# A change to a kernel

A Trainium2 kernel in raw Bass. Each change is traced through the code before it is run; then its result is given, and at the end why.

## The inputs

From the reference program:

~~~python
kernel_name = 'mk_lm_tower_d1_tok_ids1024_r4_0fcf2e'
~~~

The reference program's inputs, by name, type and shape:

~~~text
x: int32 [8, 512]
L0_tok_emb: float32 [8000, 256]
L0_attn_Wk: float32 [256, 1024]
L0_attn_Wv: float32 [256, 1024]
L0_attn_Wo: float32 [1024, 256]
L0_attn_gate: float32 [16, 2]
L0_attn_freqs: float32 [16, 64]
L0_ffn_w1: float32 [1024, 256]
L0_ffn_conv_w: float32 [1024, 1, 3]
L0_ffn_conv_b: float32 [1024]
L0_ffn_w2: float32 [256, 1024]
~~~

## The kernel

This version passes the check below. Parts that the changes do not touch are left out, as marked.

~~~python
from contextlib import ExitStack
import numpy as np
import concourse.bass as bass
from concourse import mybir
F32 = mybir.dt.float32
F16 = mybir.dt.float16
I32 = mybir.dt.int32
U32 = mybir.dt.uint32
ALU = mybir.AluOpType
ACT = mybir.ActivationFunctionType
AX = mybir.AxisListType
P = 128
SEQS, T, D, C = 8, 512, 256, 1024
VOCAB = 8000
TT = T // P
CT = C // P
DT = D // P
ROWS = SEQS * TT
GROUPS = 4
GC = CT // GROUPS
ROUND = 1.5 * 2.0**23
UNIT = 64.0
ROUND_UNIT = ROUND * UNIT
TURN = 2.0 * np.pi
PHASE = 10.0
KEY_SCALE = float(np.float32(PHASE * UNIT / TURN))
SIN_SCALE = float(np.nextafter(np.float32(TURN / UNIT), np.float32(0)))
TURN_HI = np.floor(TURN * 2**12) / 2**12
TURN_LO = float(np.float32(TURN - TURN_HI))
INV_TURN = float(np.float32(1 / TURN))
PI_DOWN = float(np.nextafter(np.float32(np.pi), np.float32(0)))
HALF_PI = float(np.float32(np.pi / 2))
Q16 = 1536.0
LN_EPS = 1e-5
QUANT_EPS = 1e-5
KEYS = 3
def key_buffer(j):
    return j % KEYS
def key_before(j):
    return max(i for i in range(j - CT, j) if i % CT % KEYS == j % KEYS)
UP = {3: (0, 1, 2), 4: (3, 4, 5), 5: (6, 7, None)}
def up_tiles(j, ffn):
    return UP.get(j, (None,) * 3) if ffn else (None,) * 3
def upto(b, j, per=CT):
    return b * per + (j + 1)
def wait_for(eng, sem, count):
    if isinstance(count, int) and count <= 0:
        return
    eng.wait_ge(sem, count)
def build(nc, tokens, emb, w_key, w_value, w_out, small, w_up, w_down, shape_consts, out):
    with ExitStack() as ctx:
        def sb(name, shape, dt=F32):
            return ctx.enter_context(nc.sbuf_tensor(name, shape, dt))
        def ps(name, shape, dt=F32):
            return ctx.enter_context(nc.psum_tensor(name, shape, dt))
        def sem(name):
            return ctx.enter_context(nc.semaphore(name))
        idx = sb("idx", [P, ROWS], I32)
        h = sb("h", [P, ROWS * D])
        inv_sqrt = sb("inv_sqrt", [P, TT])
        smalls = sb("smalls", [P, CT * 7])
        freq = smalls[:, 0:CT]
        gate = smalls[:, CT:3 * CT].rearrange("p (c g) -> p c g", g=2)
        taps_in = smalls[:, 3 * CT:6 * CT]
        bias = smalls[:, 6 * CT:7 * CT]
        taps = sb("taps", [P, CT * 3])
# ... lines 67 to 69 left out
        up_w = sb("up_w", [P, DT, C], F16)
        down_w = sb("down_w", [P, CT, D], F16)
        ident = sb("ident", [P, P])
        ident16 = sb("ident16", [P, P], F16)
        minus_ident = sb("minus_ident", [P, P])
        minus_ident16 = sb("minus_ident16", [P, P], F16)
        ones = sb("ones", [P, P])
        ones16 = sb("ones16", [P, 1], F16)
        minus_q16 = sb("minus_q16", [1, P], F16)
        down_colsum = sb("down_colsum", [1, D], F16)
        half_pi = sb("half_pi", [P, 1])
        c_eps = sb("c_eps", [P, TT])
        c_minus_half = sb("c_minus_half", [P, TT])
# ... lines 83 to 93 left out
        h2 = sb("h2", [P, TT, D])
# ... lines 95 to 100 left out
        mem = [sb(f"mem{i}", [P, 4, T + 2]) for i in range(2)]
        rot = [sb(f"rot{i}", [P, 4, T]) for i in range(2)]
        att = [sb(f"att{i}", [P, T]) for i in range(2)]
        hid = sb("hid", [P, CT, T])
        hid_q = [sb(f"hid_q{i}", [P, C], F16) for i in range(2)]
        hid_qt = [sb(f"hid_qt{i}", [P, CT, P], F16) for i in range(2)]
        amax = sb("amax", [P, TT])
        x_unscale = sb("x_unscale", [P, TT])
        x_scale = sb("x_scale", [P, TT])
        hmax = sb("hmax", [P, TT])
        h_unscale = sb("h_unscale", [P, TT])
        h_scale = sb("h_scale", [P, TT])
        out_scale = sb("out_scale", [P, TT])
        abs_sum = sb("abs_sum", [P, 2])
        w_mean = sb("w_mean", [P, 2])
        w_scale = sb("w_scale", [P, 2])
        key_stage = prod[0][:, :, :].rearrange("p a t -> p (a t)")
        value_stage = prod[1][:, :, :].rearrange("p a t -> p (a t)")
        mem_flat = [m[:, :, :].rearrange("p a t -> p (a t)") for m in mem]
        up_stage = mem_flat[0][:, 0:DT * C]
        down_stage = mem_flat[1][:, 0:CT * D]
        pos_row = h2[:, 0:2, :].rearrange("p a d -> p (a d)")
        angles = [rotor[:, g * GC:(g + 1) * GC, 0, :] for g in range(GROUPS)]
        turns = [hid[:, g * GC:(g + 1) * GC, :] for g in range(GROUPS)]
        uv_ps = ps("uv_ps", [P, 2 * T])
        u_ps, v_ps = uv_ps[:, 0:T], uv_ps[:, T:2 * T]
        o_ps = ps("o_ps", [P, TT, D])
        turn_ps = ps("turn_ps", [P, 2 * T])
        hp = [ps(f"hp{i}", [P, T]) for i in range(2)]
# ... lines 130 to 132 left out
        def buffer(p, i, buffers):
            return buffers[i % 2 if isinstance(p, int) and p == SEQS - 1 else 0]
        idx_in, key_in, value_in, out_w_in = sem("idx_in"), sem("key_in"), sem("value_in"), sem("out_w_in")
# ... lines 136 to 138 left out
        consts_set, idents_cleared, idents_set = sem("consts_set"), sem("idents_cleared"), sem("idents_set")
# ... lines 140 to 143 left out
        abs_summed, abs_total, w_step, ternary, colsum_ready, colsum_set = (
            sem("abs_summed"), sem("abs_total"), sem("w_step"), sem("ternary"), sem("colsum_ready"), sem("colsum_set"))
# ... lines 146 to 148 left out
            sem("x_ready"), sem("xt_ready"), sem("x_hi"), sem("x_rest"), sem("x_lo"))
        u_ready, v_ready, round_ready, frac_ready = sem("u_ready"), sem("v_ready"), sem("round_ready"), sem("frac_ready")
        whole_ready = sem("whole_ready")
        abs_ready, trig_ready, prod_ready = sem("abs_ready"), sem("trig_ready"), sem("prod_ready")
        scanned, filled, post_ready, pair_ready, att_ready, out_done = (
            sem("scanned"), sem("filled"), sem("post_ready"), sem("pair_ready"), sem("att_ready"), sem("out_done"))
        h2_ready, stats2_ready, norm2_ready, rstd2_step = (
            sem("h2_ready"), sem("stats2_ready"), sem("norm2_ready"), sem("rstd2_step"))
        x2_ready, quant_step, xq_ready, xqt_ready, xq_hi, xq_rest, xq_lo = (
            sem("x2_ready"), sem("quant_step"), sem("xq_ready"), sem("xqt_ready"), sem("xq_hi"), sem("xq_rest"),
            sem("xq_lo"))
        up_ready, mid_ready, left_ready, conv_ready, hid_ready = (
            sem("up_ready"), sem("mid_ready"), sem("left_ready"), sem("conv_ready"), sem("hid_ready"))
        ht_ready, hscale_step, outscale_ready, hq_ready, qt_ready, qt_copied, down_ready, y_ready = (
            sem("ht_ready"), sem("hscale_step"), sem("outscale_ready"), sem("hq_ready"), sem("qt_ready"),
            sem("qt_copied"), sem("down_ready"), sem("y_ready"))
        out_bank, last_pair, last_turned = sem("out_bank"), sem("last_pair"), sem("last_turned")
        stored = sem("stored")
        def h_tile(b, i, n=1):
            return h[:, bass.ds((b * TT + i) * D, n * D)]
        block = ctx.enter_context(nc.Block())
        @block.sync
        def _(sp):
            sp.dma_start(idx[:, :], tokens).then_inc(idx_in, 16)
            sp.dma_start(smalls[:, :], small).then_inc(small_in, 16)
            encoding = shape_consts[:, 0:TT * D]
            sp.dma_start(h_tile(0, 0, TT), encoding).then_inc(encoded[0], 16)
            sp.dma_start(up_stage, w_up).then_inc(up_in, 16)
            sp.dma_start(h_tile(1, 0, TT), encoding).then_inc(encoded[1], 16)
            sp.wait_ge(gathered[0], 16 * TT)
            sp.dma_start(down_stage, w_down).then_inc(down_in, 16)
            sp.dma_start(key_stage, w_key).then_inc(key_in, 16)
            sp.dma_start(h[:, 2 * TT * D:].rearrange("p (b x) -> p b x", b=SEQS - 2),
                         encoding.rearrange("p (b x) -> p b x", b=1).broadcast_to([P, SEQS - 2, TT * D])
                         ).then_inc(encoded[2], 16)
            sp.dma_start(value_stage, w_value).then_inc(value_in, 16)
            sp.dma_start(inv_sqrt[:, :], shape_consts[:, TT * D:]).then_inc(out_w_in, 16)
            sp.dma_start(out_w[:, :, :].rearrange("p c d -> p (c d)"), w_out).then_inc(out_w_in, 16)
            def store(b):
                wait_for(sp, y_ready, upto(b, TT - 1, TT))
                sp.dma_start(out[:, bass.ds(b * TT * D, TT * D)], h_tile(b, 0, TT)).then_inc(stored, 16)
            with sp.Fori(0, SEQS) as b:
                store(b)
            sp.wait_ge(stored, 16 * SEQS)
        @block.gpsimd
        def _(pool):
            pool.memset(ident[:, :], 0.0).then_inc(idents_cleared, 1)
            pool.memset(ident16[:, :], 0.0).then_inc(idents_cleared, 1)
            pool.memset(minus_ident[:, :], 0.0).then_inc(idents_cleared, 1)
            pool.memset(minus_ident16[:, :], 0.0).then_inc(idents_cleared, 1)
            pool.iota(hid[:, CT - 1, :].bitcast(I32), pattern=[[1, T]], base=0, channel_multiplier=0).then_inc(pos_set, 1)
            def gather(b):
                part = min(b, 2)
                if b <= 2:
                    pool.wait_ge(encoded[part], 16)
                for i in range(b * TT, (b + 1) * TT):
                    pool.indirect_dma_start(
                        out=h[:, i * D:(i + 1) * D], out_offset=None, in_=emb,
                        in_offset=bass.IndirectOffsetOnAxis(ap=idx[:, i:i + 1].bitcast(U32), axis=0),
                        bounds_check=VOCAB - 1, oob_is_err=True, compute_op=ALU.add).then_inc(gathered[part], 16)
            def rsqrt(norm, rstd, step, base):
                shifted, result = rstd[:, 0, :], rstd[:, 1, :]
                pool.tensor_tensor(shifted, norm[:, :, 1], c_eps[:, :], ALU.add).then_inc(step, 1)
                wait_for(pool, step, base + 1)
                pool.tensor_tensor(result, shifted, c_minus_half[:, :], ALU.pow).then_inc(step, 1)
            def scales(norm, rstd, offset, step, base):
                rsqrt(norm, rstd, step, base)
                minus_mean, result = offset[:, 0, :], offset[:, 1, :]
                pool.tensor_tensor(minus_mean, norm[:, :, 0], c_minus_one[:, :], ALU.mult).then_inc(step, 1)
                wait_for(pool, step, base + 3)
                pool.tensor_tensor(result, minus_mean, rstd[:, 1, :], ALU.mult).then_inc(step, 1)
            def norm1_scales(b):
                wait_for(pool, norm1_ready, b + 1)
                wait_for(pool, x_ready, b)
                scales(norm1, rstd1, offset1, rstd1_step, b * 4)
            def norm2_scales(p):
                wait_for(pool, norm2_ready, p + 1)
                scales(norm2, rstd2, offset2, rstd2_step, p * 4)
# ... lines 227 to 236 left out
            def fill(b, j):
                wait_for(pool, scanned, upto(b, j))
                m, q = mem[j % 2], prod[j % 2]
                pool.tensor_tensor(m[:, :, 1:T + 1:2], m[:, :, 0:T:2], q[:, :, 0:T:2], ALU.add).then_inc(filled, 1)
            def add_parts(b, j):
                wait_for(pool, post_ready, upto(b, j))
                r = rot[j % 2]
                pool.tensor_tensor(r[:, 0:2, :], r[:, 0:2, :], r[:, 2:4, :], ALU.add).then_inc(pair_ready, 1)
                wait_for(pool, pair_ready, upto(b, j))
                wait_for(pool, out_done, upto(b, j - 2))
                pool.tensor_tensor(att[j % 2][:, :], r[:, 0, :], r[:, 1, :], ALU.add).then_inc(att_ready, 1)
            def sequence(b, ffn, more):
                for j in range(CT):
                    if ffn and j == 0:
                        add_parts(b - 1, CT - 1)
                    fill(b, j)
                    if ffn and j == 1:
                        norm2_scales(b - 1)
                    if more and j == 1:
                        norm1_scales(b + 1)
                    if j > 0:
                        add_parts(b, j - 1)
# ... lines 259 to 264 left out
        def _(act):
# ... lines 266 to 270 left out
            for g in range(GROUPS):
# ... lines 272 to 274 left out
                act.wait_ge(angle_ready, g + 1)
                act.activation(turns[g], angles[g], ACT.Copy, scale=INV_TURN, bias=ROUND).then_inc(turns_rounded, 1)
                act.wait_ge(turns_rounded, g + 1)
                act.activation(turns[g], turns[g], ACT.Copy, bias=-ROUND).then_inc(turns_ready, 1)
            act.wait_ge(key_in, 16)
            act.activation(key_w[:, 0, :, :].rearrange("p k c -> p (k c)"), key_stage, ACT.Copy,
                           scale=KEY_SCALE).then_inc(key_hi, 1)
            def turns_again(g):
                act.wait_ge(angle_step, 2 * (g + 1))
                act.activation(turns[g], angles[g], ACT.Copy, scale=INV_TURN, bias=ROUND).then_inc(turns_rounded, 1)
                act.wait_ge(turns_rounded, GROUPS + g + 1)
                act.activation(turns[g], turns[g], ACT.Copy, bias=-ROUND).then_inc(turns_ready, 1)
            act.wait_ge(zeros_set, 1)
            def rotor_trig(g):
                act.wait_ge(angle_step, 2 * GROUPS + 2 * (g + 1))
                act.activation(turns[g], angles[g], ACT.Abs).then_inc(rotor_abs, 1)
                act.activation(rotor[:, g * GC:(g + 1) * GC, 1, :], angles[g], ACT.Sin).then_inc(rotor_abs, 1)
                act.wait_ge(rotor_abs, 2 * g + 2)
                act.activation(angles[g], turns[g], ACT.Sin, bias=half_pi[:, :], scale=-1.0).then_inc(rotor_ready, 1)
            def normalise(b):
                for i in range(TT):
                    x = act.activation(x_norm[:, i, :], h_tile(b, i), ACT.Identity, scale=rstd1[:, 1, i:i + 1],
                                       bias=offset1[:, 1, i:i + 1])
                x.then_inc(x_ready, 1)
            def split_high(b, k):
                wait_for(act, xt_ready, upto(b, k, DT))
                if k == 0:
                    wait_for(act, v_ready, upto(b, -1))
                act.activation(x_parts[:, 0, k, :], uv_ps[:, k * T:(k + 1) * T], ACT.Copy).then_inc(x_hi, 1)
            def split_low(b, k):
                wait_for(act, x_rest, upto(b, k, DT))
                act.activation(x_parts[:, 1, k, :], uv_ps[:, k * T:(k + 1) * T], ACT.Copy).then_inc(x_lo, 1)
            def normalise2(p):
                wait_for(act, rstd2_step, (p + 1) * 4)
                for i in range(TT):
                    x = act.activation(x_norm[:, i, :], h2[:, i, :], ACT.Identity, scale=rstd2[:, 1, i:i + 1],
                                       bias=offset2[:, 1, i:i + 1])
                x.then_inc(x2_ready, 1)
            def round_x(p):
                wait_for(act, quant_step, p * 4 + 3)
                for i in range(TT):
                    x = act.activation(x_norm[:, i, :], x_norm[:, i, :], ACT.Copy, scale=x_scale[:, i:i + 1], bias=ROUND)
                x.then_inc(quant_step, 1)
            def split_xq_high(p):
                wait_for(act, xqt_ready, p + 1)
                act.activation(xq_parts[:, 0, :, :].rearrange("p k t -> p (k t)"), turn_ps[:, :], ACT.Copy).then_inc(xq_hi, 1)
            def split_xq_low(p):
                wait_for(act, xq_rest, p + 1)
                act.activation(xq_parts[:, 1, :, :].rearrange("p k t -> p (k t)"), turn_ps[:, :], ACT.Copy).then_inc(xq_lo, 1)
            def round_phase(b, j):
                wait_for(act, u_ready, upto(b, j))
                wait_for(act, frac_ready, upto(b, j - 1))
                act.activation(whole[:, :], u_ps[:, :], ACT.Copy, bias=ROUND_UNIT).then_inc(round_ready, 1)
                wait_for(act, round_ready, upto(b, j))
                act.activation(whole[:, :], whole[:, :], ACT.Copy, bias=-ROUND_UNIT).then_inc(whole_ready, 1)
            def trig(b, j):
                k = key[key_buffer(j)]
                wait_for(act, post_ready, upto(b, key_before(j)))
                wait_for(act, frac_ready, upto(b, j))
                act.activation(k[:, 0, 1:T + 1], u_ps[:, :], ACT.Abs).then_inc(abs_ready, 1)
                act.activation(k[:, 1, 1:T + 1], u_ps[:, :], ACT.Sin, scale=SIN_SCALE)
                wait_for(act, abs_ready, upto(b, j))
                act.activation(k[:, 0, 1:T + 1], k[:, 0, 1:T + 1], ACT.Sin, bias=half_pi[:, :],
                               scale=-SIN_SCALE).then_inc(trig_ready, 1)
            def conv_mid(p, i):
                wait_for(act, up_ready, upto(p, i))
                act.activation(hid[:, i, :], hp[i % 2][:, :], ACT.Copy, scale=taps[:, 3 * i + 1:3 * i + 2]).then_inc(mid_ready, 1)
            def silu(p, i):
                wait_for(act, conv_ready, upto(p, i))
                act.activation(hid[:, i, :], hid[:, i, :], ACT.Silu, bias=bias[:, i:i + 1]).then_inc(hid_ready, 1)
            def quantise(p, i):
                wait_for(act, hscale_step, upto(p, i, TT) * 3)
                if i >= 2:
                    wait_for(act, qt_ready, upto(p, i - 2, TT))
                act.activation(hid_q[i % 2][:, :], buffer(p, i, turned_hid), ACT.Copy, bias=Q16,
                               scale=h_scale[:, i:i + 1]).then_inc(hq_ready, 1)
            def copy_qt(p, i):
                wait_for(act, qt_ready, upto(p, i, TT))
                if i >= 2:
                    wait_for(act, down_ready, upto(p, i - 2, TT))
                act.activation(hid_qt[i % 2][:, :, :].rearrange("p c t -> p (c t)"), buffer(p, i, qt_ps),
                               ACT.Copy).then_inc(qt_copied, 1)
            def sequence(b, ffn, more):
                p = b - 1
                for j in range(CT):
                    first, second, third = up_tiles(j, ffn)
                    before_third = up_tiles(j - 1, ffn)[2]
                    next_first = up_tiles(j + 1, ffn)[0]
                    if ffn and j == 6:
                        copy_qt(p, 0)
                        quantise(p, 1)
                    if more and j == 3:
                        wait_for(act, rstd1_step, (b + 2) * 4)
                    if j < CT - 1:
                        round_phase(b, j + 1)
                        if ffn and j == 2:
                            round_x(p)
                        if before_third is not None:
                            silu(p, before_third)
                        if second is not None:
                            conv_mid(p, second)
                        if first is not None:
                            silu(p, first)
                        trig(b, j + 1)
                        if ffn and j == 2:
                            split_xq_high(p)
                            split_xq_low(p)
                    elif more:
                        split_high(b + 1, 0)
                        if ffn:
                            copy_qt(p, 2)
                        split_low(b + 1, 0)
                        split_high(b + 1, 1)
                        split_low(b + 1, 1)
                        if ffn:
                            quantise(p, 3)
                        round_phase(b + 1, 0)
                        if ffn:
                            copy_qt(p, 3)
                        trig(b + 1, 0)
                    else:
                        copy_qt(p, 2)
                        quantise(p, 3)
                        copy_qt(p, 3)
                    if third is not None:
                        conv_mid(p, third)
                    if second is not None:
                        silu(p, second)
                    if not ffn and j in (0, 2, 4):
                        rotor_trig(j // 2 + 1)
                    if more and j == 3:
                        normalise(b + 1)
                    if ffn and j == 1:
                        normalise2(p)
                    if next_first is not None:
                        conv_mid(p, next_first)
                    if ffn and j == 5:
                        quantise(p, 0)
                    if ffn and j == 6:
                        copy_qt(p, 1)
                        quantise(p, 2)
# ... lines 416 to 424 left out
            act.activation(value_w[:, 0, :, :].rearrange("p k c -> p (k c)"), value_stage, ACT.Copy,
                           scale=UNIT).then_inc(value_hi, 1)
            turns_again(2)
            turns_again(3)
            rotor_trig(0)
            round_phase(0, 0)
            trig(0, 0)
            act.wait_ge(colsum_ready, 1)
            act.activation(down_colsum[:, :], hp[1][0:1, 0:D], ACT.Copy).then_inc(colsum_set, 1)
            sequence(0, False, True)
            with act.Fori(1, SEQS - 1) as b:
                sequence(b, True, True)
            sequence(SEQS - 1, True, False)
            last = SEQS - 1
            normalise2(last)
            round_x(last)
            for k in range(DT):
                act.wait_ge(last_turned, k + 1)
                act.activation(xq_parts[:, 0, k, :], turn_ps[:, k * T:(k + 1) * T], ACT.Copy).then_inc(xq_hi, 1)
            for i in range(CT):
                conv_mid(last, i)
# ... lines 446 to 451 left out
                copy_qt(last, i - 1)
            copy_qt(last, TT - 1)
        @block.tensor
        def _(pe):
            pe.wait_ge(zeros_set, 1)
            pe.wait_ge(abs_summed, 2)
            pe.matmul(hp[0][:, 0:2], ones[:, :], abs_sum[:, :], start=True, stop=True).then_inc(abs_total, 1)
            pe.wait_ge(idents_set, 4)
            def turn_half(dest, k):
                for i in range(TT):
                    tr = pe.matmul(dest[:, k * T + i * P:k * T + (i + 1) * P], x_norm[:, i, k * P:(k + 1) * P],
                                   ident[:, :], is_transpose=True, start=i == 0, stop=False, skip_group_check=True)
                return tr
            def take_off(dest, parts, k):
                return pe.matmul(dest[:, k * T:(k + 1) * T], minus_ident16[:, :], parts[:, 0, k, :], start=False,
                                 stop=True, skip_group_check=True)
            def turn_tokens(b, k):
                if k == 0:
                    wait_for(pe, x_ready, b + 1)
                    wait_for(pe, trig_ready, upto(b, -1))
                else:
                    wait_for(pe, prod_ready, upto(b, -1))
                turn_half(uv_ps, k).then_inc(xt_ready, 1)
            def take_off_high(b, k):
                wait_for(pe, x_hi, upto(b, k, DT))
                take_off(uv_ps, x_parts, k).then_inc(x_rest, 1)
            def project(ps_tile, weights, j, signal, more=False):
                n = 0
                for w, x in ((0, 0), (1, 0), (0, 1)):
                    for k in range(DT):
                        mm = pe.matmul(ps_tile[:, :], weights[:, w, k, j * P:(j + 1) * P], x_parts[:, x, k, :],
                                       start=n == 0, stop=n == 3 * DT - 1 and not more,
                                       skip_group_check=more)
                        n += 1
                mm.then_inc(signal, 1)
            def project_key(b, j):
                if j == 0:
                    wait_for(pe, x_lo, upto(b, -1, DT) + DT)
                wait_for(pe, trig_ready, upto(b, j - 1))
                project(u_ps, key_w, j, u_ready, more=True)
            def project_value(b, j):
                wait_for(pe, prod_ready, upto(b, j - 1))
                project(v_ps, value_w, j, v_ready)
            def drop_turns(b, j):
                wait_for(pe, whole_ready, upto(b, j))
                pe.matmul(u_ps[:, :], minus_ident[:, :], whole[:, :], start=False, stop=True,
                          skip_group_check=True).then_inc(frac_ready, 1)
            def project_out(b, j):
                wait_for(pe, att_ready, upto(b, j))
                if j == 0:
                    wait_for(pe, h2_ready, b)
                for i in range(TT):
                    mm = pe.matmul(o_ps[:, i, :], att[j % 2][:, i * P:(i + 1) * P], out_w[:, j, :],
                                   start=j == 0 and i % 2 == 0, stop=j == CT - 1, skip_group_check=True)
                    if isinstance(b, int) and b == SEQS - 1 and j == CT - 1 and i % 2 == 1:
                        mm.then_inc(out_bank, 1)
                if not (isinstance(b, int) and b == SEQS - 1 and j == CT - 1):
                    mm.then_inc(out_done, 1)
            def turn_xq(p):
                wait_for(pe, xq_ready, p + 1)
                turn_half(turn_ps, 0)
                turn_half(turn_ps, 1).then_inc(xqt_ready, 1)
            def take_off_xq(p):
                wait_for(pe, xq_hi, p + 1)
                take_off(turn_ps, xq_parts, 0)
                take_off(turn_ps, xq_parts, 1).then_inc(xq_rest, 1)
            def up(p, i):
                if i == 0:
                    wait_for(pe, xq_lo, p + (DT if isinstance(p, int) and p == SEQS - 1 else 1))
                if i >= 2:
                    wait_for(pe, conv_ready, upto(p, i - 2))
                for x in range(2):
                    for k in range(DT):
                        mm = pe.matmul(hp[i % 2][:, :], up_w[:, k, i * P:(i + 1) * P], xq_parts[:, x, k, :],
                                       start=x == 0 and k == 0, stop=x == 1 and k == DT - 1)
                mm.then_inc(up_ready, 1)
            def turn_hid(p, i):
                two = isinstance(p, int) and p == SEQS - 1
                if i == 0:
                    wait_for(pe, hid_ready, upto(p, CT - 1))
                elif not two:
                    wait_for(pe, hq_ready, upto(p, i - 1, TT))
                elif i >= 2:
                    wait_for(pe, hq_ready, upto(p, i - 2, TT))
                for c in range(CT):
                    tr = pe.transpose(buffer(p, i, turned_hid)[:, c * P:(c + 1) * P], hid[:, c, i * P:(i + 1) * P],
                                      ident[:, :])
                tr.then_inc(ht_ready, 1)
            def turn_q(p, i):
                two = isinstance(p, int) and p == SEQS - 1
                wait_for(pe, hq_ready, upto(p, i, TT))
                if i >= (2 if two else 1):
                    wait_for(pe, qt_copied, upto(p, i - (2 if two else 1), TT))
                for c in range(CT):
                    tr = pe.transpose(buffer(p, i, qt_ps)[:, c * P:(c + 1) * P], hid_q[i % 2][:, c * P:(c + 1) * P],
                                      ident16[:, :])
                tr.then_inc(qt_ready, 1)
            def down(p, i):
                two = isinstance(p, int) and p == SEQS - 1
                wait_for(pe, qt_copied, upto(p, i, TT))
                if i == 0:
                    wait_for(pe, conv_ready, upto(p, CT - 1))
                elif not two or i >= 2:
                    wait_for(pe, y_ready, upto(p, i - (2 if two else 1), TT))
                for c in range(CT):
                    pe.matmul(buffer(p, i, down_ps), hid_qt[i % 2][:, c, :], down_w[:, c, :], start=c == 0, stop=False)
                pe.matmul(buffer(p, i, down_ps), minus_q16[:, :], down_colsum[:, :], start=False,
                          stop=True).then_inc(down_ready, 1)
            def sequence(b, ffn, more):
                p = b - 1
                for j in range(CT):
                    _, second, third = up_tiles(j, ffn)
                    next_first = up_tiles(j + 1, ffn)[0]
                    if ffn and j == 6:
                        turn_hid(p, 1)
                        turn_q(p, 0)
                    if j < CT - 1:
                        project_key(b, j + 1)
                        if second is not None:
                            up(p, second)
                        project_value(b, j + 1)
                        if ffn and j == 6:
                            down(p, 0)
                        drop_turns(b, j + 1)
                        if ffn and j == 2:
                            turn_xq(p)
                            take_off_xq(p)
                    else:
                        if ffn:
                            turn_hid(p, 3)
                        if more:
                            turn_tokens(b + 1, 0)
                        if ffn:
                            turn_q(p, 2)
                        if more:
                            take_off_high(b + 1, 0)
                            turn_tokens(b + 1, 1)
                            take_off_high(b + 1, 1)
                        if ffn:
                            down(p, 2)
                        if more:
                            project_key(b + 1, 0)
                        if ffn:
                            turn_q(p, 3)
                        if more:
                            project_value(b + 1, 0)
                            drop_turns(b + 1, 0)
                        if ffn:
                            down(p, 3)
                    if third is not None:
                        up(p, third)
                    if ffn and j == 6:
                        turn_hid(p, 2)
                        turn_q(p, 1)
                    if ffn and j == 5:
                        turn_hid(p, 0)
                    if j >= 2:
                        project_out(b, j - 2)
                    elif ffn and j == 0:
                        project_out(p, CT - 2)
                        project_out(p, CT - 1)
                    if next_first is not None:
                        up(p, next_first)
                    if ffn and j == 6:
                        down(p, 1)
# ... lines 617 to 623 left out
            drop_turns(0, 0)
            pe.wait_ge(ternary, 2)
            for c in range(CT):
                mm = pe.matmul(hp[1][0:1, 0:D], ones16[:, :], down_w[:, c, :], start=c == 0, stop=c == CT - 1)
            mm.then_inc(colsum_ready, 1)
            pe.wait_ge(out_w_in, 32)
            sequence(0, False, True)
            pe.wait_ge(colsum_set, 1)
            with pe.Fori(1, SEQS - 1) as b:
                sequence(b, True, True)
            sequence(SEQS - 1, True, False)
            last = SEQS - 1
            project_out(last, CT - 2)
# ... lines 637 to 648 left out
                down(last, i)
        @block.vector
        def _(dve):
            dve.memset(c_eps[:, :], LN_EPS)
            dve.memset(c_minus_one[:, :], -1.0)
            dve.memset(c_minus_half[:, :], -0.5).then_inc(consts_set, 1)
            dve.memset(ones[:, :], 1.0)
            dve.memset(ones16[:, :], 1.0)
            dve.memset(minus_q16[:, :], -Q16)
            for k in key:
                dve.memset(k[:, :, 0:1], 0.0)
            dve.memset(half_pi[:, :], HALF_PI).then_inc(zeros_set, 1)
            def statistics(b):
                if isinstance(b, int) and b < 2:
                    dve.wait_ge(gathered[b], 16 * TT)
                wait_for(dve, rstd1_step, b * 4)
                dve.memset(aggregate_go[:, :], 0.0)
                for i in range(TT):
                    r = dve.bn_stats(stats1[:, i, :], h_tile(b, i))
                r.then_inc(stats1_ready, 1)
                wait_for(dve, stats1_ready, b + 1)
                dve.memset(aggregate_go[:, :], 0.0)
                for i in range(TT):
                    r = dve.bn_aggr(norm1[:, i, :], stats1[:, i, :])
                r.then_inc(norm1_ready, 1)
            def subtract_turns(g, n, parts):
                dve.wait_ge(turns_ready, n + 1)
                for k, part in enumerate(parts):
                    if k:
                        dve.wait_ge(angle_step, 2 * n + k)
                    dve.scalar_tensor_tensor(angles[g], turns[g], -part, angles[g], ALU.mult, ALU.add).then_inc(angle_step, 1)
            def subtract_again(g):
                subtract_turns(g, GROUPS + g, (TURN,))
                dve.wait_ge(angle_step, 2 * (GROUPS + g) + 1)
                dve.tensor_scalar(angles[g], angles[g], PI_DOWN, -PI_DOWN, ALU.min, ALU.max).then_inc(angle_step, 1)
            def split_weights(w, stage, scale, high):
                dve.wait_ge(high, 1)
                dve.scalar_tensor_tensor(w[:, 1, :, :].rearrange("p k c -> p (k c)"), stage, scale,
                                         w[:, 0, :, :].rearrange("p k c -> p (k c)"), ALU.mult,
                                         ALU.subtract).then_inc(weights_split, 1)
# ... lines 689 to 721 left out
            def products(b, j):
                q, k = prod[j % 2], key[key_buffer(j)]
                if isinstance(b, int) and b == 0 and j % GC == 0:
                    dve.wait_ge(rotor_ready, j // GC + 1)
                v = v_ps[:, :].rearrange("p (a t) -> p a t", a=1).broadcast_to([P, 2, T])
                wait_for(dve, v_ready, upto(b, j))
                wait_for(dve, filled, upto(b, j - 2))
                dve.tensor_tensor(q[:, 0:2, :], v, rotor[:, j, :, :], ALU.mult)
                wait_for(dve, trig_ready, upto(b, j))
                dve.tensor_tensor(q[:, 2:4, :], v, k[:, :, 0:T], ALU.mult).then_inc(prod_ready, 1)
            def scans(b, j):
                q, m = prod[j % 2], mem[j % 2]
                wait_for(dve, prod_ready, upto(b, j))
                wait_for(dve, post_ready, upto(b, j - 2))
                for s in range(4):
                    r = dve.tensor_tensor_scan(m[:, s, 2:T + 2:2], q[:, s, 0:T:2], q[:, s, 1:T:2], 0.0, ALU.add, ALU.add)
                r.then_inc(scanned, 1)
            def rotate_back(b, j):
                m, k = mem[j % 2], key[key_buffer(j)]
                wait_for(dve, filled, upto(b, j))
                wait_for(dve, att_ready, upto(b, j - 2))
                r = rot[j % 2]
                dve.scalar_tensor_tensor(r[:, 0:2, :], m[:, 0:2, 1:T + 1], gate[:, j, 0:1], rotor[:, j, :, :],
                                         ALU.mult, ALU.mult)
                dve.scalar_tensor_tensor(r[:, 2:4, :], m[:, 2:4, 1:T + 1], gate[:, j, 1:2], k[:, :, 1:T + 1],
                                         ALU.mult, ALU.mult).then_inc(post_ready, 1)
            def residual(p):
                final = isinstance(p, int) and p == SEQS - 1
                if not final:
                    wait_for(dve, out_done, upto(p, CT - 1))
                for i in range(TT):
                    if final and i % 2 == 0:
                        dve.wait_ge(out_bank, i // 2 + 1)
                    r = dve.scalar_tensor_tensor(h2[:, i, :], o_ps[:, i, :], inv_sqrt[:, i:i + 1], h_tile(p, i),
                                                 ALU.mult, ALU.add)
                r.then_inc(h2_ready, 1)
                wait_for(dve, h2_ready, p + 1)
                for i in range(TT):
                    r = dve.bn_stats(stats2[:, i, :], h2[:, i, :])
                r.then_inc(stats2_ready, 1)
                wait_for(dve, stats2_ready, p + 1)
                dve.memset(aggregate_go[:, :], 0.0)
                for i in range(TT):
                    r = dve.bn_aggr(norm2[:, i, :], stats2[:, i, :])
                r.then_inc(norm2_ready, 1)
            def scale_x(p):
                wait_for(dve, x2_ready, p + 1)
                dve.tensor_reduce(amax[:, :], x_norm[:, :, :], AX.X, ALU.max, apply_absolute_value=True).then_inc(quant_step, 1)
                wait_for(dve, quant_step, p * 4 + 1)
                dve.tensor_scalar(x_unscale[:, :], amax[:, :], QUANT_EPS, 1.0 / 127.0, ALU.max, ALU.mult).then_inc(quant_step, 1)
                wait_for(dve, quant_step, p * 4 + 2)
                dve.reciprocal(x_scale[:, :], x_unscale[:, :]).then_inc(quant_step, 1)
            def unscale_x(p):
                wait_for(dve, quant_step, p * 4 + 4)
                for i in range(TT):
                    r = dve.tensor_scalar(x_norm[:, i, :], x_norm[:, i, :], ROUND, x_unscale[:, i:i + 1], ALU.subtract, ALU.mult)
                r.then_inc(xq_ready, 1)
            def side_taps(p, i):
                wait_for(dve, mid_ready, upto(p, i))
                dve.scalar_tensor_tensor(hid[:, i, 1:T], hp[i % 2][:, 0:T - 1], taps[:, 3 * i:3 * i + 1], hid[:, i, 1:T],
                                         ALU.mult, ALU.add).then_inc(left_ready, 1)
                wait_for(dve, left_ready, upto(p, i))
                dve.scalar_tensor_tensor(hid[:, i, 0:T - 1], hp[i % 2][:, 1:T], taps[:, 3 * i + 2:3 * i + 3],
                                         hid[:, i, 0:T - 1], ALU.mult, ALU.add).then_inc(conv_ready, 1)
            def hid_scale(p, i):
                n = (p * TT + i) * 3
# ... lines 788 to 795 left out
                dve.tensor_scalar(out_scale[:, i:i + 1], h_unscale[:, i:i + 1], w_mean[:, 1:2], None,
                                  ALU.mult).then_inc(outscale_ready, 1)
            def finish(p, i):
                wait_for(dve, outscale_ready, upto(p, i, TT))
                wait_for(dve, down_ready, upto(p, i, TT))
                dve.scalar_tensor_tensor(h_tile(p, i), buffer(p, i, down_ps), out_scale[:, i:i + 1], h2[:, i, :], ALU.mult,
                                         ALU.add).then_inc(y_ready, 1)
            def sequence(b, ffn, more):
                p = b - 1
                for j in range(CT):
                    first, second, third = up_tiles(j, ffn)
                    if j > 0 or not ffn:
                        products(b, j)
                    if ffn and j == 2:
                        scale_x(p)
                    if first is not None and j > 3:
                        side_taps(p, first)
                    if ffn and j == 6:
                        hid_scale(p, 1)
                    if ffn and j == 7:
                        finish(p, 1)
                        hid_scale(p, 3)
                    scans(b, j)
                    if ffn and j == 2:
                        unscale_x(p)
                    if first is not None and j == 3:
                        side_taps(p, first)
                    if second is not None:
                        side_taps(p, second)
                    if ffn and j == 1:
                        residual(p)
                    if more and j == 0:
                        statistics(b + 1)
                    if j > 0:
                        rotate_back(b, j - 1)
                    if ffn and j == 6:
                        finish(p, 0)
                    if third is not None:
                        side_taps(p, third)
                    if ffn and j == 5:
                        hid_scale(p, 0)
                    if ffn and j == 6:
                        hid_scale(p, 2)
                    if ffn and j == 7:
                        finish(p, 2)
                    if j == 7 and more:
                        rotate_back(b, CT - 1)
                        products(b + 1, 0)
                    if ffn and j == 7:
                        finish(p, 3)
            sequence(0, False, True)
            dve.wait_ge(gathered[2], 16 * TT * (SEQS - 2))
            with dve.Fori(1, SEQS - 1) as b:
                sequence(b, True, True)
# ... lines 850 to 853 left out
            r = rot[(CT - 1) % 2]
            dve.tensor_tensor(r[:, 0:2, :], r[:, 0:2, :], r[:, 2:4, :], ALU.add).then_inc(last_pair, 1)
            dve.wait_ge(last_pair, 1)
            dve.wait_ge(att_ready, upto(last, CT - 2))
            dve.wait_ge(out_done, upto(last, CT - 3))
            dve.tensor_tensor(att[(CT - 1) % 2][:, :], r[:, 0, :], r[:, 1, :], ALU.add).then_inc(att_ready, 1)
            residual(last)
            scale_x(last)
            unscale_x(last)
            for k in range(DT):
                dve.wait_ge(xq_hi, last + 1 + k)
                dve.tensor_tensor(xq_parts[:, 1, k, :], turn_ps[:, k * T:(k + 1) * T], xq_parts[:, 0, k, :],
                                  ALU.subtract).then_inc(xq_lo, 1)
# ... lines 867 to 874 left out
def shape_constants():
    pos = np.arange(T, dtype=np.float32)[:, None]
    i = np.arange(D)
    denom = np.power(np.float32(10000.0), (2 * (i // 2)).astype(np.float32) / np.float32(D)).astype(np.float32)
    angle = (pos / denom).astype(np.float32)
    enc = np.where(i % 2 == 0, np.sin(angle), np.cos(angle)).astype(np.float32)
    enc = enc.reshape(TT, P, D).transpose(1, 0, 2).reshape(P, TT * D)
    inv = (1.0 / (UNIT * np.sqrt(np.arange(1, T + 1, dtype=np.float64)))).astype(np.float32).reshape(TT, P).T
    return np.ascontiguousarray(np.concatenate([enc, inv], axis=1))
def kernel(x, L0_tok_emb, L0_attn_Wk, L0_attn_Wv, L0_attn_Wo, L0_attn_gate, L0_attn_freqs, L0_ffn_w1,
           L0_ffn_conv_w, L0_ffn_conv_b, L0_ffn_w2):
    import concourse.bacc as bacc
    from concourse.bass_utils import run_bass_kernel_spmd
    def rows_to_partitions(a, tiles):
        a = np.asarray(a)
        return a.reshape(tiles, P, -1).transpose(1, 0, 2).reshape(P, -1)
    head = C // np.asarray(L0_attn_freqs).shape[0]
    small = np.concatenate([
        rows_to_partitions(np.asarray(L0_attn_freqs).reshape(C, 1), CT),
        rows_to_partitions(np.repeat(np.asarray(L0_attn_gate), head, axis=0), CT),
        rows_to_partitions(np.asarray(L0_ffn_conv_w).reshape(C, 3), CT),
        rows_to_partitions(np.asarray(L0_ffn_conv_b).reshape(C, 1), CT)], axis=1)
    arrays = {
        "tokens": np.asarray(x).reshape(ROWS, P).T,
        "emb": np.asarray(L0_tok_emb),
        "w_key": rows_to_partitions(L0_attn_Wk, DT),
        "w_value": rows_to_partitions(L0_attn_Wv, DT),
        "w_out": rows_to_partitions(L0_attn_Wo, CT),
        "small": small,
        "w_up": rows_to_partitions(np.asarray(L0_ffn_w1).T, DT),
        "w_down": rows_to_partitions(np.asarray(L0_ffn_w2).T, CT),
        "shape_consts": shape_constants(),
    }
    arrays = {k: np.ascontiguousarray(v) for k, v in arrays.items()}
    nc = bacc.Bacc("TRN2", target_bir_lowering=False, num_devices=1)
    args = [nc.dram_tensor(k, v.shape, mybir.dt.from_np(v.dtype), kind="ExternalInput").ap() for k, v in arrays.items()]
    result = nc.dram_tensor("result", (P, ROWS * D), F32, kind="ExternalOutput").ap()
    build(nc, *args, result)
    r = run_bass_kernel_spmd(nc, [arrays], core_ids=[0])
    got = r.results[0]["result"]
    return got.reshape(P, SEQS, TT, D).transpose(1, 2, 0, 3).reshape(SEQS, T, D)
~~~

## The check

Each version is built for the chip and then run in the instruction-level simulator with its race detector on. The run must end, and the outputs must be finite and agree with the reference within bounds. A version can fail by a data race, a semaphore race, a deadlock, NaN or inf, wrong values, a read of memory that it has not written, or a refusal by the build. The simulator fills memory that was never written with NaN and refuses most reads of bytes that still belong to an earlier tile.

## Change 1, to the kernel above

~~~diff
--- before.py
+++ after.py
@@ -57,7 +57,8 @@
             return ctx.enter_context(nc.semaphore(name))
         idx = sb("idx", [P, ROWS], I32)
         h = sb("h", [P, ROWS * D])
-        inv_sqrt = sb("inv_sqrt", [P, TT])
+        roots = sb("roots", [P, 2 * TT])
+        inv_sqrt, unit_sqrt = roots[:, 0:TT], roots[:, TT:2 * TT]
         smalls = sb("smalls", [P, CT * 7])
         freq = smalls[:, 0:CT]
         gate = smalls[:, CT:3 * CT].rearrange("p (c g) -> p c g", g=2)
@@ -73,7 +74,6 @@
         ident16 = sb("ident16", [P, P], F16)
         minus_ident = sb("minus_ident", [P, P])
         minus_ident16 = sb("minus_ident16", [P, P], F16)
-        ones = sb("ones", [P, P])
         ones16 = sb("ones16", [P, 1], F16)
         minus_q16 = sb("minus_q16", [1, P], F16)
         down_colsum = sb("down_colsum", [1, D], F16)
@@ -104,6 +104,7 @@
         hid = sb("hid", [P, CT, T])
         hid_q = [sb(f"hid_q{i}", [P, C], F16) for i in range(2)]
         hid_qt = [sb(f"hid_qt{i}", [P, CT, P], F16) for i in range(2)]
+        sqrt_diags = sb("sqrt_diags", [P, TT, P])
         amax = sb("amax", [P, TT])
         x_unscale = sb("x_unscale", [P, TT])
         x_scale = sb("x_scale", [P, TT])
@@ -120,6 +121,7 @@
         up_stage = mem_flat[0][:, 0:DT * C]
         down_stage = mem_flat[1][:, 0:CT * D]
         pos_row = h2[:, 0:2, :].rearrange("p a d -> p (a d)")
+        ones = att[0][:, 0:P]
         angles = [rotor[:, g * GC:(g + 1) * GC, 0, :] for g in range(GROUPS)]
         turns = [hid[:, g * GC:(g + 1) * GC, :] for g in range(GROUPS)]
         uv_ps = ps("uv_ps", [P, 2 * T])
@@ -152,6 +154,7 @@
         abs_ready, trig_ready, prod_ready = sem("abs_ready"), sem("trig_ready"), sem("prod_ready")
         scanned, filled, post_ready, pair_ready, att_ready, out_done = (
             sem("scanned"), sem("filled"), sem("post_ready"), sem("pair_ready"), sem("att_ready"), sem("out_done"))
+        roots_set = sem("roots_set")
         h2_ready, stats2_ready, norm2_ready, rstd2_step = (
             sem("h2_ready"), sem("stats2_ready"), sem("norm2_ready"), sem("rstd2_step"))
         x2_ready, quant_step, xq_ready, xqt_ready, xq_hi, xq_rest, xq_lo = (
@@ -182,7 +185,7 @@
                          encoding.rearrange("p (b x) -> p b x", b=1).broadcast_to([P, SEQS - 2, TT * D])
                          ).then_inc(encoded[2], 16)
             sp.dma_start(value_stage, w_value).then_inc(value_in, 16)
-            sp.dma_start(inv_sqrt[:, :], shape_consts[:, TT * D:]).then_inc(out_w_in, 16)
+            sp.dma_start(roots[:, :], shape_consts[:, TT * D:]).then_inc(out_w_in, 16)
             sp.dma_start(out_w[:, :, :].rearrange("p c d -> p (c d)"), w_out).then_inc(out_w_in, 16)
             def store(b):
                 wait_for(sp, y_ready, upto(b, TT - 1, TT))
@@ -304,6 +307,16 @@
             def split_low(b, k):
                 wait_for(act, x_rest, upto(b, k, DT))
                 act.activation(x_parts[:, 1, k, :], uv_ps[:, k * T:(k + 1) * T], ACT.Copy).then_inc(x_lo, 1)
+            def residual(p):
+                final = isinstance(p, int) and p == SEQS - 1
+                wait_for(act, scanned, upto(p, CT - 1) if final else upto(p + 1, 0))
+                if not final:
+                    wait_for(act, out_done, upto(p, CT - 1))
+                for i in range(TT):
+                    if final and i % 2 == 0:
+                        act.wait_ge(out_bank, i // 2 + 1)
+                    r = act.activation(h2[:, i, :], o_ps[:, i, :], ACT.Copy, scale=inv_sqrt[:, i:i + 1])
+                r.then_inc(h2_ready, 1)
             def normalise2(p):
                 wait_for(act, rstd2_step, (p + 1) * 4)
                 for i in range(TT):
@@ -366,6 +379,8 @@
                     if more and j == 3:
                         wait_for(act, rstd1_step, (b + 2) * 4)
                     if j < CT - 1:
+                        if ffn and j == 1:
+                            residual(p)
                         round_phase(b, j + 1)
                         if ffn and j == 2:
                             round_x(p)
@@ -429,6 +444,11 @@
             rotor_trig(0)
             round_phase(0, 0)
             trig(0, 0)
+            act.wait_ge(out_w_in, 32)
+            act.wait_ge(idents_set, 4)
+            for i in range(TT):
+                d = act.activation(sqrt_diags[:, i, :], ident[:, :], ACT.Copy, scale=unit_sqrt[:, i:i + 1])
+            d.then_inc(roots_set, 1)
             act.wait_ge(colsum_ready, 1)
             act.activation(down_colsum[:, :], hp[1][0:1, 0:D], ACT.Copy).then_inc(colsum_set, 1)
             sequence(0, False, True)
@@ -436,6 +456,7 @@
                 sequence(b, True, True)
             sequence(SEQS - 1, True, False)
             last = SEQS - 1
+            residual(last)
             normalise2(last)
             round_x(last)
             for k in range(DT):
@@ -455,7 +476,7 @@
         def _(pe):
             pe.wait_ge(zeros_set, 1)
             pe.wait_ge(abs_summed, 2)
-            pe.matmul(hp[0][:, 0:2], ones[:, :], abs_sum[:, :], start=True, stop=True).then_inc(abs_total, 1)
+            pe.matmul(hp[0][:, 0:2], ones, abs_sum[:, :], start=True, stop=True).then_inc(abs_total, 1)
             pe.wait_ge(idents_set, 4)
             def turn_half(dest, k):
                 for i in range(TT):
@@ -500,9 +521,12 @@
                 wait_for(pe, att_ready, upto(b, j))
                 if j == 0:
                     wait_for(pe, h2_ready, b)
+                    for i in range(TT):
+                        pe.matmul(o_ps[:, i, :], sqrt_diags[:, i, :], h_tile(b, i), start=i % 2 == 0, stop=False,
+                                  skip_group_check=True)
                 for i in range(TT):
                     mm = pe.matmul(o_ps[:, i, :], att[j % 2][:, i * P:(i + 1) * P], out_w[:, j, :],
-                                   start=j == 0 and i % 2 == 0, stop=j == CT - 1, skip_group_check=True)
+                                   start=False, stop=j == CT - 1, skip_group_check=True)
                     if isinstance(b, int) and b == SEQS - 1 and j == CT - 1 and i % 2 == 1:
                         mm.then_inc(out_bank, 1)
                 if not (isinstance(b, int) and b == SEQS - 1 and j == CT - 1):
@@ -627,6 +651,7 @@
                 mm = pe.matmul(hp[1][0:1, 0:D], ones16[:, :], down_w[:, c, :], start=c == 0, stop=c == CT - 1)
             mm.then_inc(colsum_ready, 1)
             pe.wait_ge(out_w_in, 32)
+            pe.wait_ge(roots_set, 1)
             sequence(0, False, True)
             pe.wait_ge(colsum_set, 1)
             with pe.Fori(1, SEQS - 1) as b:
@@ -652,7 +677,7 @@
             dve.memset(c_eps[:, :], LN_EPS)
             dve.memset(c_minus_one[:, :], -1.0)
             dve.memset(c_minus_half[:, :], -0.5).then_inc(consts_set, 1)
-            dve.memset(ones[:, :], 1.0)
+            dve.memset(ones, 1.0)
             dve.memset(ones16[:, :], 1.0)
             dve.memset(minus_q16[:, :], -Q16)
             for k in key:
@@ -745,16 +770,7 @@
                                          ALU.mult, ALU.mult)
                 dve.scalar_tensor_tensor(r[:, 2:4, :], m[:, 2:4, 1:T + 1], gate[:, j, 1:2], k[:, :, 1:T + 1],
                                          ALU.mult, ALU.mult).then_inc(post_ready, 1)
-            def residual(p):
-                final = isinstance(p, int) and p == SEQS - 1
-                if not final:
-                    wait_for(dve, out_done, upto(p, CT - 1))
-                for i in range(TT):
-                    if final and i % 2 == 0:
-                        dve.wait_ge(out_bank, i // 2 + 1)
-                    r = dve.scalar_tensor_tensor(h2[:, i, :], o_ps[:, i, :], inv_sqrt[:, i:i + 1], h_tile(p, i),
-                                                 ALU.mult, ALU.add)
-                r.then_inc(h2_ready, 1)
+            def statistics2(p):
                 wait_for(dve, h2_ready, p + 1)
                 for i in range(TT):
                     r = dve.bn_stats(stats2[:, i, :], h2[:, i, :])
@@ -823,7 +839,7 @@
                     if second is not None:
                         side_taps(p, second)
                     if ffn and j == 1:
-                        residual(p)
+                        statistics2(p)
                     if more and j == 0:
                         statistics(b + 1)
                     if j > 0:
@@ -857,7 +873,7 @@
             dve.wait_ge(att_ready, upto(last, CT - 2))
             dve.wait_ge(out_done, upto(last, CT - 3))
             dve.tensor_tensor(att[(CT - 1) % 2][:, :], r[:, 0, :], r[:, 1, :], ALU.add).then_inc(att_ready, 1)
-            residual(last)
+            statistics2(last)
             scale_x(last)
             unscale_x(last)
             for k in range(DT):
@@ -880,7 +896,8 @@
     enc = np.where(i % 2 == 0, np.sin(angle), np.cos(angle)).astype(np.float32)
     enc = enc.reshape(TT, P, D).transpose(1, 0, 2).reshape(P, TT * D)
     inv = (1.0 / (UNIT * np.sqrt(np.arange(1, T + 1, dtype=np.float64)))).astype(np.float32).reshape(TT, P).T
-    return np.ascontiguousarray(np.concatenate([enc, inv], axis=1))
+    root = (1.0 / inv.astype(np.float64)).astype(np.float32)
+    return np.ascontiguousarray(np.concatenate([enc, inv, root], axis=1))
 def kernel(x, L0_tok_emb, L0_attn_Wk, L0_attn_Wv, L0_attn_Wo, L0_attn_gate, L0_attn_freqs, L0_ffn_w1,
            L0_ffn_conv_w, L0_ffn_conv_b, L0_ffn_w2):
     import concourse.bacc as bacc
~~~

### Trace

1. Hunks in order.
 - `inv_sqrt` becomes `roots[:, 0:TT]`, with `unit_sqrt` as the other half of a [P, 8] tile.
 - The tile `ones` is dropped. `sqrt_diags` [P, 4, 128] F32 is added. `ones` becomes `att[0][:, 0:P]`.
 - The semaphore `roots_set` is added, and the DMA now fills `roots`.
 - ACT gains `residual(p)`, called at j == 1 and once for the last sequence, plus a setup block that builds `sqrt_diags`.
 - PE uses the new `ones`, puts four diagonal matmuls on `h_tile(b, i)` at j == 0 into `o_ps`, sets `start=False` on the old matmuls, and waits on `roots_set`.
 - DVE's `residual` becomes `statistics2`, without the `out_done`/`out_bank` waits and the h2 write.
 - The host appends `root` to `shape_consts`.

2. Shapes of the constants. `inv` and `root` are [128, 4] each, so `shape_consts` has 1024 + 8 columns. `shape_consts[:, TT * D:]` is 8 wide, and `roots` is [128, 8]. The increment stays 16, and out_w adds 16, so `wait_ge(out_w_in, 32)` means that both have landed in full. This closes.

3. Algebra. Row p of `sqrt_diags[:, i, :]` is the identity row scaled by `unit_sqrt[p, i]`, so lhsT.T @ rhs gives h times 64·sqrt(t+1). The attention matmuls add to it, and ACT multiplies by `inv_sqrt`. The result is h + o·inv, as before, up to fp32 rounding of a product close to 1. Both matmul operands are F32. Zeros of the diagonal meet gathered embeddings, which are finite. The values agree.

4. PSUM bits. `o_ps` is 4 × 256 × 4 = 4096 bytes, two banks; i = 0, 1 share one and i = 2, 3 the other. The diagonal matmul with i = 0 has `start=True` and clears the whole bank; i = 1 has `start=False`, finds its columns' bits clear and overwrites. i = 2, 3 do the same in the next bank. All four come before the first att matmul, whose `start=False` then adds. The Trainium skill's PSUM page allows this use: one clear by the first matmul in the bank, with disjoint columns. No partial sum is lost.

5. Does PE read h before the gather lands? For b = 0, `wait_for(pe, att_ready, upto(b, j))` asks for 1. That comes from Pool after `post_ready`, from DVE after `gathered[0]` in `statistics(0)` through the x_norm chain that PE itself consumed. For b = 1 DVE waits `gathered[1]` in sequence 0; for b = 2 to 7 `dve.wait_ge(gathered[2], 16 * TT * (SEQS - 2))` precedes the loop. `att_ready` for each b follows these. The later overwrite of `h_tile(p)` is in `finish(p, i)`, behind `down_ready`, which PE raises well after its reads of `h_tile(p)`; matmuls complete in program order. Both directions are ordered.

6. Is `sqrt_diags` written before its first read? ACT waits `out_w_in` 32 and `idents_set` 4, writes four slices and raises `roots_set` on the last. PE waits `roots_set` 1 before `sequence(0, ...)`. Could this lock? ACT reaches the block after `trig(0, 0)`, which needs `frac_ready` 1 from PE's `drop_turns(0, 0)`, placed before PE's wait. ACT's next wait is `colsum_ready`, which PE also raises before `roots_set`. The SP DMAs need only `gathered[0]`. No cycle appears.

7. `ones` over `att[0]`. DVE's memset precedes `zeros_set`, which PE waits on. The next writer of att[0] is Pool's `add_parts(0, 0)`, with `post_ready` 1 and its own `pair_ready` 1 in front, as `out_done` is at -1 and skipped. `post_ready` 1 comes after DVE's `products(0, 0)`, which waits `v_ready` 1; PE raised that in a later matmul than the one reading `ones`. Matmuls complete in order, so the read is over.

8. Overwriting h2 from ACT: earlier readers are ACT's `normalise2` and DVE's `finish(p - 1, i)`. At j == 1 ACT waits `scanned` upto(b, 0). DVE raises that in `scans(b, 0)`, after `finish(b - 2, 3)` at the end of the previous sequence. For b = 2 the count is 17, after `finish(0, 3)`. `out_done` alone would not cover it, since `rotate_back(b, 7)` precedes `finish(p, 3)`; the `scanned` wait does.

9. Final h2 write. `scanned` 64 comes from `scans(7, 7)`, and DVE issues `finish(6, 2)` and `finish(6, 3)` after it. Is h2 overwritten early? ACT also waits `out_bank` 1, raised in `project_out(last, 7)`, which needs `att_ready` 64. The 64th increment is DVE's `att` tensor_tensor after `sequence(SEQS - 1, ...)`, hence after both finishes. The suspicion closes on `act.wait_ge(out_bank, i // 2 + 1)`.

10. Bank use by ACT. In the loop ACT reads `o_ps` after `out_done` upto(p, 7), and PE's next write waits `h2_ready` ≥ b, raised on ACT's fourth activation. ACT is strict FIFO. In the last sequence `out_bank` 1 follows i = 1, so ACT reads the first bank while PE writes the second; 2 follows i = 3. No collision. Copy from PSUM with a per-partition scale is legal on ACT.

11. Progress at b = 1. ACT at j == 1 waits `scanned` 9 and `out_done` 8 before `round_phase(1, 2)`. PE's j == 0 runs `project_key(1, 1)`, `project_value(1, 1)`, `drop_turns(1, 1)`, the last needing `whole_ready` from ACT's j == 0, already issued. Then `project_out(0, 6)` needs Pool's `add_parts(0, 6)`, from the previous sequence, and `(0, 7)` needs `add_parts(0, 7)`, which Pool runs first in the sequence. DVE's `scans(1, 0)` needs products made in the previous sequence. Nothing waits on ACT's j == 1. DVE then takes `h2_ready` 1 in `statistics2(0)`, Pool takes `norm2_ready`, and ACT's `normalise2` follows. PE at j == 2 needs `h2_ready` 1. At b = 4 the counts are `scanned` 33 and `out_done` 32; at b = 7 they are 57 and 56. No circular wait.

12. Removed DVE block: gone are `out_done`, `out_bank` and one h2 write. `statistics2` waits `h2_ready` p + 1, which implies them, and the stats and aggregation waits stay.

13. Space. Growth is 2048 + 16 − 512 = 1552 bytes per partition. The printed large tiles plus those inferred from use (weights, rotor, key, prod, parts, x_norm) come to about 212,000 to 212,700, against about 208 KiB. Some declarations are left out, so the exact total cannot be formed. The removal of the 512-byte `ones` is consistent with a layout that just fits. This remains the main uncertainty.

14. Operand legality. `h_tile(b, i)` on PE inside `Fori` is a register-offset moving operand; ACT and DVE take the same AP. The Trainium skill does not say anything against it for PE, and the operand keeps 128 partitions and 256 columns.

15. Weighing. No fault was found in ordering, bits or values. The riskiest access is the last ACT write of h2 against `finish(6, 3)`, closed by `out_bank` through `att_ready` 64. The tight space is the remaining risk. The forecast is a pass.

Verdict before the run: it passes the check (chance of passing: 82 in 100).

### Result

The version passed the check.

## Why change 1 passed

A near version failed with a data race:

~~~text
RaceCondition: Single-core race (core 0)
WRITE(h2) without proper synchronization with prior op READ(h2) which is DVE instruction #253, but this WRITE is only synchronized with DVE instructions through #252.
Prior Instruction I-2949 : DVE TensorScalarPtr out=[dt.float32@h_set:R[DVE_tmp_2947][[8192, 128], [1, 256]]] in=[dt.float32@hp1_set:[[512, 128], [1, 256]], dt.float32@out_scale_set+3:[[4, 128], [1, 1]], dt.float32@h2_set+768:[[1024, 128], [1, 256]]] op0=AluOpType.mult reverse0=False op1=AluOpType.add reverse1=False apply_transpose=False is_tensor_scalar_addr=False is_scalar_tensor_tensor=True is_tensor_tensor_scan=False negate_second_output=False  update:S[y_ready]++1
[cut]
~~~

From that version to this one:

~~~diff
--- before.py
+++ after.py
@@ -310,4 +310,5 @@
             def residual(p):
                 final = isinstance(p, int) and p == SEQS - 1
+                wait_for(act, scanned, upto(p, CT - 1) if final else upto(p + 1, 0))
                 if not final:
                     wait_for(act, out_done, upto(p, CT - 1))
~~~

The easiest place to break is the write of `h2` slice 3 by the new ACT `residual(p)`, because DVE's `finish(b - 2, 3)` of the sequence before still reads `h2` slice 3. Through `att_ready`, `out_done` upto(p, 7) reaches back only to `rotate_back(p, CT - 1)`, which DVE issues before `products(p + 1, 0)` and `finish(p - 1, 3)`. ACT's earlier waits add little: `frac_ready` implies `project_value(b, 1)`, so `prod_ready` upto(b, 0). That covers the products but not the finish behind them.

The near version lacked `wait_for(act, scanned, upto(p, CT - 1) if final else upto(p + 1, 0))`. Its message names WRITE(h2) against a DVE read of `h2_set+768`, slice 3, in an instruction that raises `y_ready`. It is synchronized only through #252 while the read is #253. #252 is likely the last op of `products`; the register-held address puts the read in the loop, and `y_ready` with column 3 of `out_scale` makes it `finish(p, 3)`.

With the wait, ACT needs `scanned` b * 8 + 1 (17 at b = 2), raised by `scans(b, 0)`, behind that finish on DVE. The deciding rule, an ordering wait between engines over one buffer, comes from the message and the code. In the old kernel DVE wrote `h2` itself, behind its own wait on `prod_ready` upto(b, 1) in `scans(b, 1)`, which reaches past that finish.

At the end `out_bank` holds: it needs `att_ready` 64 from DVE, issued after `finish(6, 3)`.

On a chip. No chip run of this version is shown, and a pass in the simulator leaves that open.

The trace in hindsight. The forecast was right. Step 8 decided it: it says that `out_done` alone would not cover `finish(p, 3)`, which the near version's message shows.

Step 11 is false where it says "Nothing waits on ACT's j == 1": `statistics2(0)` on DVE waits `h2_ready` 1, raised there, and PE waits `whole_ready` from its `round_phase`. The true fact is that nothing feeding ACT's waits 9 and 8 depends on it, so no cycle follows. Its counts recompute correctly.

Step 8's list of earlier `h2` readers leaves out DVE's `bn_stats` in `statistics2(p - 1)`; ACT's own `normalise2(p - 1)` already waits behind it through `rstd2_step`, so no race follows.

Step 13's growth of 1552 bytes recomputes. Its total rested on inferred, left-out declarations; the pass settles that the build fits. Steps 5, 6 and 7 lean partly on left-out setup lines.

To carry over. When the write of a buffer moves to another engine, find the last reader that the old engine's own waits covered, and check that a wait of the new engine reaches past that reader, not only past the producer of its input.
